# A change to a kernel

A Trainium2 kernel in raw Bass. Each change is traced through the code before it is run; then its result is given, and at the end why.

## The inputs

The reference program's inputs, by name, type and shape:

~~~text
x: float32 [6250, 256]
src: int32 [100000]
dst: int32 [100000]
L0_gnn_w0: float32 [256, 256]
L0_gnn_w1: float32 [256, 256]
L0_mix_Wq: float32 [256, 256]
L0_mix_Wkv: float32 [512, 256]
L0_mix_Wproj: float32 [256, 256]
L0_mix_bproj: float32 [256]
L0_ffn_W_gat: float32 [256, 16]
L0_ffn_att_src: float32 [4, 4]
L0_ffn_att_dst: float32 [4, 4]
L0_ffn_b_gat: float32 [16]
L0_ffn_ln_gamma: float32 [16]
L0_ffn_ln_beta: float32 [16]
L0_ffn_W1: float32 [4, 256, 512]
L0_ffn_b1: float32 [4, 512]
L0_ffn_W2: float32 [4, 512, 256]
L0_ffn_b2: float32 [4, 256]
L0_ffn_edge_index: int32 [2, 131072]
~~~

## The kernel

This version passes the check below. Parts that the changes do not touch are left out, as marked.

~~~python
# ... lines 1 to 8 stand in the diff
BANK = 512
N, D = 6250, 256
NB = -(-N // P)
TAIL = N - (NB - 1) * P
NPAD = NB * P
C = D // P
HEAD = 32
EPS = 1e-5
NE, F = 4, 512
FC = F // P
GH, GC = 4, 4
HW = GH * GC
ROW = HW + GH
# ... lines 22 to 39 stand in the diff
        self.tensor, self.words, self.at = tensor, words, 0
    def take(self, n, dtype=F32):
        words = n if dtype in (F32, I32) else -(-n // 2)
        a = self.at
        self.at += words
        assert self.at <= self.words, (self.at, self.words)
        ap = self.tensor[:, a:a + words]
        return ap if dtype is F32 else ap.bitcast(dtype)[:, 0:n]
class Steps:
    def __init__(self, eng, sem):
        self.eng, self.sem, self.base, self.k, self.turn = eng, sem, 0, 0, None
    def value(self):
        return self.base + self.k if self.turn is None else self.turn + (self.base + self.k)
    def did(self, ins):
        ins.then_inc(self.sem, 1)
        self.k += 1
    def settle(self):
        self.eng.wait_ge(self.sem, self.value())
    def do(self, ins):
        self.did(ins)
        self.settle()
    def enter(self, i, per_turn):
        self.base, self.k, self.turn = self.base + self.k, 0, i * per_turn
    def leave(self, turns, per_turn):
        assert self.k == per_turn, (self.k, per_turn)
        self.base, self.k, self.turn = self.base + turns * per_turn, 0, None
def layer(nc, io):
    ctx = ExitStack()
    with ctx:
        sem_names = []
        def sem(name):
            sem_names.append(name)
            return ctx.enter_context(nc.semaphore(name))
        def sb(name, cols, dtype=F32, rows=P):
            return ctx.enter_context(nc.sbuf_tensor(name, [rows, cols], dtype))
        msg_d = nc.dram_tensor("messages", (NPAD, D), F32, kind="Internal").ap()
        q_d = nc.dram_tensor("q_t", (P, C * NPAD), F32, kind="Internal").ap()
        xt_d = nc.dram_tensor("x2n_t", (P, C * NPAD), F32, kind="Internal").ap()
        row_d = nc.dram_tensor("gat_rows", (NPAD, ROW), F32, kind="Internal").ap()
# ... lines 79 to 93 stand in the diff
        w2 = ffn.take(NE * FC * D)
        xt3 = ffn.take(2 * C * P)
        hT = ffn.take(2 * F)
        outb = ffn.take(D)
# ... lines 98 to 110 stand in the diff
        ident = sb("ident", P)
        ident_b = sb("ident_b", P, BF16)
        ident_big = sb("ident_big", P, BF16)
        ones = sb("ones", P)
        ones16 = sb("ones16", 1, F16)
        before = sb("before", P)
        headmask = sb("headmask", P)
        cnt, off, til, cumt, base, totf = (sb(n, NB) for n in ("cnt", "off", "til", "cumt", "base", "totf"))
        tot = sb("tot", NB, I32)
# ... lines 120 to 141 stand in the diff
        xn2, xnT2 = ga.take(D), ga.take(D)
        hrow = ga.take(NB * ROW)
        ad_tmp = ga.take(NB * HW)
        dm = ga.take(NB * 2 * GH)
        rg = ga.take(G * ROW)
        st_gat = ga.take(G, I32)
# ... lines 148 to 176 stand in the diff
        kexp_ready, v_ready, k_ready, qexp_ready, q_ready = (sem(n) for n in (
            "kexp_ready", "v_ready", "k_ready", "qexp_ready", "q_ready"))
        msg_ready, msg_stored, msg_free, q_stored, q_free = (sem(n) for n in (
            "msg_ready", "msg_stored", "msg_free", "q_stored", "q_free"))
        ctx_used, ctx_done = sem("ctx_used"), sem("ctx_done")
        ctx_masked, cp_psum, cp_ready = sem("ctx_masked"), sem("cp_psum"), sem("cp_ready")
        q_back, den_psum, qn_ready, at_psum, at_added = (sem(n) for n in (
            "q_back", "den_psum", "qn_ready", "at_psum", "at_added"))
        conv_staged = sem("conv_staged")
        row_in = [sem(f"row_in{k}") for k in range(G)]
        conv_oh, conv_psum, conv_added = sem("conv_oh"), sem("conv_psum"), sem("conv_added")
        x2_ready = sem("x2_ready")
        xn2_ready, xt2_psum, xt2_ready, xt2_stored, xt2_free, h_psum = (sem(n) for n in (
# ... lines 190 to 203 left out
        def hold(eng, s, value):
            eng.wait_ge(s, value)
            eng.sem_inc(marks, 1)
        def columns(engine, row, at, n, most):
            return nc.values_load_multi_w_load_instructions(
                row[0:1, bass.ds(at, n)], engines=[engine], min_val=0, max_val=most,
                skip_runtime_bounds_check_because="they are columns of blocks, below the last block by construction")[1]
# ... lines 211 to 213 left out
        def _(sp):
            def load_edges(g):
                t, s = io["edges"][g]
                for dst, src in ((tg, t), (sr, s)):
                    sp.dma_start(dst[0:g.full, 0:g.T],
                                 src[0:g.full * g.T].rearrange("(p t) -> p t", t=g.T)).then_inc(edges_in[g], 16)
                    if g.rest:
                        sp.dma_start(dst[g.full:g.full + 1, 0:g.rest],
                                     src[g.full * g.T:g.E].rearrange("(p t) -> p t", t=g.rest)
                                     ).then_inc(edges_in[g], 16)
            sp.wait_ge(pads_set[CONV], 2)
# ... lines 225 to 228 left out
            sp.dma_start(x_sb[0:TAIL, (NB - 1) * D:], io["x"][(NB - 1) * P:N, :]).then_inc(x_in, 16)
# ... lines 230 to 233 left out
            for dst, src in ((w_kv, "WkvT"), (w_q, "WqT"), (w_p, "WprojT")):
                sp.dma_start(dst.rearrange("p (c n) -> p c n", c=C), io[src].rearrange(chunked, p=P)).then_inc(w_in, 16)
            sp.dma_start(bp_row[:], io["bproj"].rearrange("(a n) -> a n", a=1)).then_inc(w_in, 16)
            sp.dma_start(b1_col[:], io["b1T"]).then_inc(small_in, 16)
# ... lines 238 to 243 stand in the diff
                hold(sp, msg_ready, t + 2)
                sp.dma_start(msg_d[bass.ds(t * P, P), :], msgb).then_inc(msg_stored, 16)
                hold(sp, q_ready, t + 2)
                sp.dma_start(q_dv[:, :, bass.ds(t * P, P)], qq.rearrange("p (c n) -> p c n", c=C)).then_inc(q_stored, 16)
                hold(sp, msg_stored, t * 16 + 16)
                sp.sem_inc(msg_free, 1)
                hold(sp, q_stored, t * 16 + 16)
                sp.sem_inc(q_free, 1)
# ... lines 252 to 259 stand in the diff
            with sp.Fori(0, NB) as t:
                hold(sp, xt2_ready, t + 1)
                sp.dma_start(xt_dv[:, :, bass.ds(t * P, P)], xnT2.rearrange("p (c n) -> p c n", c=C)).then_inc(xt2_stored, 16)
                hold(sp, xt2_stored, t * 16 + 16)
                sp.sem_inc(xt2_free, 1)
            sp.wait_ge(hrow_ready, 1)
            sp.dma_start(row_d.rearrange("(t p) r -> p t r", p=P), hrow.rearrange("p (t r) -> p t r", r=ROW)).then_inc(hrow_stored, 16)
            sp.wait_ge(m_ready, GAT.NT // HALF)
            sp.dma_start(w1.rearrange("p (c n) -> p c n", c=C), io["W1"].rearrange(chunked, p=P)).then_inc(ffn_in, 16)
            sp.dma_start(w2.rearrange("p (c n) -> p c n", c=NE * FC), io["W2"].rearrange(chunked, p=P)).then_inc(ffn_in, 16)
# ... lines 270 to 272 left out
            sp.sem_inc(out_free, 1)
# ... lines 274 to 285 left out
        def _(pool):
            gp = nc.gpsimd
# ... lines 288 to 305 left out
            gp.tensor_scalar(ident_big[:], ident[:], BIG, None, ALU.mult).then_inc(const_ready, 1)
            for h in range(P // HEAD):
                pool.wait_ge(const_ready, 11 + h)
                gp.memset(headmask[h * HEAD:(h + 1) * HEAD, h * HEAD:(h + 1) * HEAD], 1.0).then_inc(const_ready, 1)
            pool.wait_ge(const_ready, 11 + P // HEAD)
            for g in (CONV, GAT):
                gp.memset(idx[g][:], 0).then_inc(const_ready, 1)
                gp.memset(dlo[g][:], -1.0).then_inc(const_ready, 1)
            def gather(g, table, width, dest, stage, staged, arrived):
                with pool.Fori(0, g.NT // G) as i:
                    for k in range(G):
                        if k % HALF == 0:
                            hold(pool, staged, i * 2 + (k // HALF + 1))
                        gp.indirect_dma_start(
# ... lines 320 to 325 stand in the diff
            gather(GAT, row_d, ROW, rg, st_gat, gat_staged, gat_in)
        @block.vector
        def _(dve):
# ... lines 329 to 411 stand in the diff
                for a, w in g.chunks:
                    do(V.tensor_scalar(tmp[:, 0:w], idx[g][:, a:a + w], 255, None, ALU.bitwise_and))
                    do(V.tensor_scalar(dlo[g][:, a:a + w], tmp[:, 0:w], -1.0, None, ALU.add))
# ... lines 415 to 421 stand in the diff
                st.leave(NB, 1)
                st.settle()
                me, mo, ve, vo = dve_s[:, :, 1], dve_s[:, :, 4], dve_s[:, :, 2], dve_s[:, :, 5]
# ... lines 425 to 431 left out
                V.tensor_tensor(var[:], st2[:], st1[:], ALU.add).then_inc(var_ready[n], 1)
                dve.wait_ge(std_ready[n], 1)
                do(V.reciprocal(rstd[:], st2[:]))
            def normalise(out, t):
# ... lines 436 to 464 stand in the diff
                do(V.tensor_scalar(ks[:, c * P:(c + 1) * P], headmask[:], ps[:, 6, 256 + c:257 + c], None, ALU.mult))
            V.memset(signal_word[:], 0.0).then_inc(ctx_masked, 1)
            dve.wait_ge(cp_psum, 1)
            V.tensor_copy(cpw[:, 0:D], ps[:, 3, 0:D]).then_inc(cp_ready, 1)
# ... lines 469 to 501 stand in the diff
                dve.wait_ge(xt2_psum, t + 1)
                normalise(xn2, t).then_inc(xn2_ready, 1)
            dve.wait_ge(h_psum, NB)
# ... lines 505 to 520 left out
            with dve.Fori(0, GAT.NT // G) as i:
                ats = columns(DVE, dm_at, i * G, G, dm_most)
                for k in range(G + 1):
# ... lines 524 to 527 left out
                    if k:
                        j = k - 1
                        m4 = mx[:, (j % 4) * GH:(j % 4 + 1) * GH]
                        dst = dm[:, bass.ds(ats[j] + GH, GH)]
# ... lines 532 to 548 left out
            def onehots(par, first):
# ... lines 550 to 605 left out
            do(V.memset(hrow[:, 0:NB * NE], 0.0))
            for e in range(NE):
                for j in range(NE):
# ... lines 609 to 615 stand in the diff
            do(V.reciprocal(st1[:], st1[:]))
            do(V.tensor_tensor(g3, g3, st1[:].rearrange("p (t a) -> p t a", a=1).broadcast_to((P, NB, NE)), ALU.mult))
            dve.sem_inc(y_taken, 2)
            with dve.Fori(0, NB) as t:
                hold(dve, out_free, t + 1)
                for e in range(NE):
                    dve.wait_ge(y_psum, t * NE + (e + 3))
                    if e:
                        dve.wait_ge(y_taken, t * NE + (e + 2))
                    V.scalar_tensor_tensor(outb, ps[:, 6 + e % 2, 0:D], gate[:, bass.ds(t * NE + e, 1)],
                                           outb if e else nodes(x_sb, t), ALU.mult, ALU.add).then_inc(y_taken, 1)
        @block.scalar
        def _(act):
            A = nc.scalar.activation
# ... lines 630 to 637 left out
            def take_block(t, last=False):
                act.wait_ge(kv_psum, t + 1)
                act.wait_ge(ctx_used, t + 1)
                A(kexp, ps[:, 5, 0:D], ACT.Exp).then_inc(kexp_ready, 1)
                A(vv, ps[:, 5, D:2 * D], ACT.Copy).then_inc(v_ready, 1)
# ... lines 643 to 645 left out
                A(msgb, ps[:, 4, D:2 * D], ACT.Copy).then_inc(msg_ready, 1)
                act.wait_ge(q_psum, t + 1)
                A(qexp, ps[:, 7, 0:D], ACT.Exp).then_inc(qexp_ready, 1)
                if not last:
                    take_xt(t + 2)
# ... lines 651 to 666 stand in the diff
                act.wait_ge(xt2_free, t + 1)
                A(xnT2, ps[:, 3, 0:D], ACT.Copy).then_inc(xt2_ready, 1)
            act.wait_ge(hrow_ready, 1)
# ... lines 670 to 673 left out
            with act.Fori(0, GAT.NT // G) as i:
                for h in range(2):
# ... lines 676 to 679 left out
                    act.wait_ge(max_psum, i * G + (h + 1) * HALF)
# ... lines 681 to 695 left out
            with act.Fori(0, NB) as t:
                for e in range(NE):
                    act.wait_ge(hid_psum, t * NE + (e + 1))
                    act.wait_ge(y_psum, t * NE + (e + 1))
                    for c in range(FC):
                        ins = A(hT[:, (e % 2) * F + c * P:(e % 2) * F + (c + 1) * P],
# ... lines 702 to 704 left out
        def _(pe):
            M = nc.tensor.matmul
            def transposed(src):
                for c in range(C):
                    ins = nc.tensor.transpose(ps[:, 3, c * P:(c + 1) * P], src[:, c * P:(c + 1) * P], ident[:])
                return ins
            def chunks(out, left, right):
                for c in range(C):
                    ins = M(out, left[c], right[c], start=(c == 0), stop=(c == C - 1))
                return ins
            def cut(ap, w):
                return [ap[:, c * w:(c + 1) * w] for c in range(C)]
# ... lines 717 to 748 stand in the diff
            pe.wait_ge(sorts[CONV]["block_known"], 1)
            M(ps[:, 6, :], zero16[:], iota_t[:, 0:BANK], start=True, stop=False, skip_group_check=True)
            pe.sem_inc(ctx_used, 1)
            pe.wait_ge(xn_ready, 1)
            transposed(xn).then_inc(xt_psum, 1)
            def project(t, rows_, last=False):
                pe.wait_ge(xt_ready, t + 1)
                chunks(ps[:, 5, :], cut(xnT, P), cut(w_kv, 512)).then_inc(kv_psum, 1)
                pe.wait_ge(msg_ready, t + 1)
                chunks(ps[:, 4, :], cut(xnT, P), cut(w_wk, 512)).then_inc(w_psum, 1)
                pe.wait_ge(q_ready, t + 1)
                for o in range(C):
                    ins = chunks(ps[:, 7, o * P:(o + 1) * P],
# ... lines 762 to 768 left out
                for c in range(C):
                    one = slice(c * P, (c + 1) * P)
                    M(ps[:, 6, c * P:(c + 1) * P], vv[0:rows_, one], kk[0:rows_, one], start=False, stop=last,
                      skip_group_check=True)
                    ins = M(ps[:, 6, 256 + c:257 + c], kk[0:rows_, one], ones[0:rows_, 0:1], start=False, stop=last,
                            skip_group_check=True)
                ins.then_inc(ctx_used, 1)
            pe.sem_inc(msg_ready, 1)
            pe.sem_inc(q_ready, 1)
            with pe.Fori(0, NB - 1) as t:
                project(t, P)
# ... lines 780 to 811 stand in the diff
            with pe.Fori(0, NB) as t:
                pe.wait_ge(xn2_ready, t + 1)
                transposed(xn2).then_inc(xt2_psum, 1)
                pe.wait_ge(xt2_ready, t + 1)
                out = flat[:, bass.ds(t * HW, HW)]
                chunks(out, cut(xnT2, P), cut(w_g, HW)).then_inc(h_psum, 1)
# ... lines 818 to 820 left out
            pe.sem_inc(max_psum, G)
            four = ident_big[:].rearrange("p (a n) -> p a n", a=1).broadcast_to((P, GH, P))
            with pe.Fori(0, GAT.NT // G) as i:
                for k in range(G):
                    bank = 4 + k % 4
# ... lines 826 to 830 left out
                    for h in range(GH):
                        s1 = sbf[:, k * GH + h:k * GH + h + 1].broadcast_to((P, P))
                        ins = M(ps[:, bank, h * P:(h + 1) * P], s1, ident_b[:], start=False, stop=(h == GH - 1))
# ... lines 834 to 836 left out
            def turn_onehots(b, par):
                pe.wait_ge(oh_ready, b * HALF + HALF)
                for k in range(HALF):
                    ins = nc.tensor.transpose(ps[:, 4 + k // 4, (k % 4) * P:(k % 4 + 1) * P],
                                              ohf[par][:, k * P:(k + 1) * P], ident[:])
                ins.then_inc(ohT_psum, 1)
            def fetch_targets(b):
                ats = columns(PE, dm_at, b * HALF, HALF, dm_most)
                pe.wait_ge(ohT_ready, b + 1)
                for k in range(HALF):
                    ins = M(ps[:, 6, k * 2 * GH:(k + 1) * 2 * GH], ohT[:, k * P:(k + 1) * P],
                            dm[:, bass.ds(ats[k], 2 * GH)], start=True, stop=True)
                ins.then_inc(dm_psum, 1)
            def sum_messages(b, par):
                ats = columns(PE, sum_at, b * HALF, HALF, sum_most)
                pe.wait_ge(m_ready, b + 1)
                for k in range(HALF):
                    ins = M(flat[:, bass.ds(ats[k], ROW)], ohf[par][:, k * P:(k + 1) * P],
# ... lines 855 to 872 left out
            def hidden(e, par):
                for f in range(FC):
                    at = e * F + f * P
# ... lines 876 to 932 left out
~~~

## The check

Each version is built for the chip and then run in the instruction-level simulator with its race detector on. The run must end, and the outputs must be finite and agree with the reference within bounds. A version can fail by a data race, a semaphore race, a deadlock, NaN or inf, wrong values, a read of memory that it has not written, or a refusal by the build. The simulator fills memory that was never written with NaN and refuses most reads of bytes that still belong to an earlier tile.

## Change 1, to the kernel above

~~~diff
--- before.py
+++ after.py
@@ -1,8 +1,8 @@
 from contextlib import ExitStack
 import concourse.bass as bass
 from concourse import mybir
-F32, I32, F16, BF16, U16 = (mybir.dt.float32, mybir.dt.int32, mybir.dt.float16, mybir.dt.bfloat16,
-                            mybir.dt.uint16)
+F32, I32, I16, F16, BF16, U16 = (mybir.dt.float32, mybir.dt.int32, mybir.dt.int16, mybir.dt.float16,
+                                 mybir.dt.bfloat16, mybir.dt.uint16)
 DVE, PE = mybir.EngineType.DVE, mybir.EngineType.PE
 ALU, ACT, AX = mybir.AluOpType, mybir.ActivationFunctionType, mybir.AxisListType
 P = 128
@@ -22,18 +22,22 @@
 G = 16
 BIG = 1e30
 HALF = 8
+RING = 4
 PER_BANK = 25
 class Graph:
-    def __init__(self, edges):
+    def __init__(self, edges, turns):
         self.E = edges
-        self.T = 2 * -(-edges // (2 * P))
+        self.turns = turns
+        self.per_turn = 2 * -(-edges // (2 * P * turns))
+        self.T = self.per_turn * turns
         most = (edges + NB * (P - 1)) // P
         self.NT = -(-most // G) * G
         self.chunks = [(a, min(BANK, self.NT - a)) for a in range(0, self.NT, BANK)]
         self.full = edges // self.T
         self.rest = edges - self.full * self.T
 CONSTS = 9 + 2 + P // HEAD + 4
-CONV, GAT = Graph(100000), Graph(131072)
+CONV = Graph(100000, NB)
+GAT = Graph(131072, CONV.NT // G)
 TM, NTM = max(CONV.T, GAT.T), max(CONV.NT, GAT.NT)
 class Carve:
     def __init__(self, tensor, words):
@@ -79,15 +83,20 @@
         q_dv = q_d.rearrange("p (c n) -> p c n", c=C)
         xt_dv = xt_d.rearrange("p (c n) -> p c n", c=C)
         x_sb = sb("x_sb", NB * D)
-        arena_words = max(NB * D + 9 * TM + NTM, GAT.NT * ROW)
+        sort_words = 3 * TM + TM // 2 + NTM + TM + (3 * (CONV.T + GAT.T)) // 2 + 2 * (CONV.T + GAT.T)
+        arena_words = max(NB * D + sort_words, GAT.NT * ROW)
         arena_t = sb("arena", arena_words)
         arena = Carve(arena_t, arena_words)
         acc = arena.take(NB * D)
         tg, sr, tmp = (arena.take(TM, I32) for _ in range(3))
-        bk, oh = arena.take(TM, F16), arena.take(TM, F16)
+        oh = arena.take(TM, F16)
         cum = arena.take(NTM)
-        pos, slo, shi = (arena.take(TM) for _ in range(3))
-        hi, lo = arena.take(TM), arena.take(TM)
+        pos = arena.take(TM)
+        bk = {g: arena.take(g.T, F16) for g in (CONV, GAT)}
+        slo = {g: arena.take(g.T, F16) for g in (CONV, GAT)}
+        shi = {g: arena.take(g.T, F16) for g in (CONV, GAT)}
+        hi = {g: arena.take(g.T) for g in (CONV, GAT)}
+        lo = {g: arena.take(g.T) for g in (CONV, GAT)}
         rows_all = arena_t[:, 0:GAT.NT * ROW]
         ffn = Carve(arena_t, arena_words)
         w1 = ffn.take(C * NE * F)
@@ -98,13 +107,14 @@
         b2_row = ffn.take(NE * D)[0:1, :]
         idx = {CONV: sb("conv_idx", CONV.NT + G, I32), GAT: sb("gat_idx", GAT.NT + G, I32)}
         dlo = {CONV: sb("conv_dlo", CONV.NT + G, F16), GAT: sb("gat_dlo", GAT.NT + G, F16)}
-        conv_at = sb("conv_at", CONV.NT, I32, 1)
-        dm_at = sb("dm_at", GAT.NT, I32, 1)
-        sum_at = sb("sum_at", GAT.NT, I32, 1)
+        conv_at = sb("conv_at", CONV.NT + 1, I16, 1)
+        dm_at = sb("dm_at", GAT.NT, I16, 1)
+        sum_at = sb("sum_at", GAT.NT, I16, 1)
         iota_t = sb("iota_t", NTM, F16)
-        slot1h = [sb(f"slot1h{k}", NTM, F16) for k in range(2)]
-        put_hi = [sb(f"put_hi{k}", P, F16) for k in range(2)]
-        put_lo = [sb(f"put_lo{k}", P, F16) for k in range(2)]
+        slot1h = [sb(f"slot1h{k}", NTM, F16) for k in range(RING)]
+        lo1h = [sb(f"lo1h{k}", P, F16) for k in range(RING)]
+        put_hi = [sb(f"put_hi{k}", P, F16) for k in range(RING)]
+        put_lo = [sb(f"put_lo{k}", P, F16) for k in range(RING)]
         iota_p = sb("iota_p", P, F16)
         iota_b = sb("iota_b", 64)
         zero16 = sb("zero16", P, F16)
@@ -120,22 +130,25 @@
         bcol = sb("bcol", 1)
         cmpb = slot1h[0]
         signal_word = sb("signal_word", 1)
-        stat = sb("stat", NB * 6)
+        stat = cum[:, 0:NB * 6]
         mean, var, rstd, st1, st2 = (sb(n, NB) for n in ("mean", "var", "rstd", "st1", "st2"))
-        shared_words = 7040
+        shared_words = 6416
         shared_t = sb("shared", shared_words)
         ph = Carve(shared_t, shared_words)
+        xn, kk, qexp = (ph.take(D) for _ in range(3))
+        ks = ph.take(C * P)
+        cpw = ph.take(C * D)
+        bp_row = ph.take(D)[0:1, :]
+        cv = Carve(shared_t, shared_words)
+        cv.at = ph.at
         w_wk = ph.take(C * 512)
         w_kv = ph.take(C * 512)
         w_q = ph.take(C * D)
         w_p = ph.take(C * D)
-        xn, xnT, kexp, kk, vv, qexp, qq, msgb = (ph.take(D) for _ in range(8))
-        ks, cbt = ph.take(C * P), ph.take(C * P)
-        cpw = ph.take(C * D)
-        bp_row = ph.take(D)[0:1, :]
-        cv = Carve(shared_t, shared_words)
+        xnT, kexp, vv, qq, msgb = (ph.take(D) for _ in range(5))
+        cbt = ph.take(C * P)
         rows = cv.take(G * D)
-        oh1 = [cv.take(P) for _ in range(2)]
+        oh1 = [cv.take(P) for _ in range(RING)]
         st_conv = cv.take(G, I32)
         ga = Carve(shared_t, shared_words)
         w_g = ga.take(C * HW)
@@ -148,29 +161,31 @@
         sbf = ga.take(G * GH, BF16)
         nohb = [ga.take(P, BF16) for _ in range(4)]
         mx = ga.take(4 * GH)
-        ohf = [ga.take(HALF * P) for _ in range(2)]
-        ohT = ga.take(HALF * P)
+        ga_one = Carve(arena_t, arena_words)
+        ga_one.at = GAT.NT * ROW
+        ohf = [ga_one.take(HALF * P) for _ in range(2)]
+        ohT = ga_one.take(HALF * P)
         zz, ee = ga.take(HALF * GH), ga.take(HALF * GH)
         msg = ga.take(HALF * ROW)
         den = ga.take(NB * GH)
         eself = ga.take(NB * GH)
         b1_col = sb("b1_col", NE * FC)
         smalls = sb("smalls", 5 * HW)
-        gate = sb("gate", NB * NE)
+        gate = ga.take(NB * NE)
         ps = ctx.enter_context(nc.psum_tensor("ps", [P, 8, BANK], F32))
         def nodes(ap, t, w=D):
             return ap[:, bass.ds(t * w, w)]
         const_ready = sem("const_ready")
         edges_in = {CONV: sem("conv_edges_in"), GAT: sem("gat_edges_in")}
-        pads_set = {CONV: sem("conv_pads_set")}
+        pads_set = {CONV: sem("conv_pads_set"), GAT: sem("gat_pads_set")}
         x_in, w_in, wg_in, ffn_in, small_in = (sem(n) for n in ("x_in", "w_in", "wg_in", "ffn_in", "small_in"))
         x_pad = sem("x_pad")
         dve_step, act_step, marks = sem("dve_step"), sem("act_step"), sem("marks")
         sorts = {}
         for g, nm in ((CONV, "conv"), (GAT, "gat")):
             sorts[g] = {k: sem(f"{nm}_{k}") for k in
-                        ("counted", "prefix", "based", "basecol", "compared", "blocks", "block_known",
-                         "onehots", "placed", "sorted")}
+                        ("unpacked", "counted", "prefix", "based", "basecol", "compared", "blocks",
+                         "block_known", "onehots", "puts", "placed", "sorted")}
         var_ready, std_ready = [sem("var1"), sem("var2")], [sem("std1"), sem("std2")]
         xn_ready, xt_psum, xt_ready = sem("xn_ready"), sem("xt_psum"), sem("xt_ready")
         kv_psum, w_psum, q_psum = sem("kv_psum"), sem("w_psum"), sem("q_psum")
@@ -238,6 +253,8 @@
             for k, name in enumerate(("att_src", "att_dst", "b_gat", "gamma", "beta")):
                 src = io[name].rearrange("(a n) -> a n", a=1).broadcast_to((P, HW))
                 sp.dma_start(smalls[:, k * HW:(k + 1) * HW], src).then_inc(small_in, 16)
+            sp.wait_ge(pads_set[GAT], 2)
+            load_edges(GAT)
             sp.sem_inc(msg_free, 1)
             sp.sem_inc(q_free, 1)
             with sp.Fori(0, NB) as t:
@@ -252,8 +269,7 @@
             with sp.Fori(0, NB) as t:
                 hold(sp, qn_ready, t + 1)
                 sp.dma_start(qexp.rearrange("p (c n) -> p c n", c=C), q_dv[:, :, bass.ds(t * P, P)]).then_inc(q_back, 16)
-            sp.wait_ge(sorts[CONV]["sorted"], 1)
-            load_edges(GAT)
+                hold(sp, q_back, t * 16 + 16)
             sp.wait_ge(x2_ready, 1)
             sp.dma_start(w_g.rearrange("p (c n) -> p c n", c=C), io["W_gat"].rearrange(chunked, p=P)).then_inc(wg_in, 16)
             sp.sem_inc(xt2_free, 1)
@@ -320,6 +336,9 @@
                             out=dest[:, k * width:(k + 1) * width], out_offset=None, in_=table,
                             in_offset=bass.IndirectOffsetOnAxis(ap=stage[:, k:k + 1], axis=0),
                         ).then_inc(arrived[k], 16)
+            pool.wait_ge(sorts[CONV]["unpacked"], 1)
+            gp.memset(tg[:], 8191).then_inc(pads_set[GAT], 1)
+            gp.memset(sr[:], 0).then_inc(pads_set[GAT], 1)
             pool.wait_ge(msg_stored, 16 * NB)
             gather(CONV, msg_d, D, rows, st_conv, conv_staged, row_in)
             pool.wait_ge(hrow_stored, 16)
@@ -329,83 +348,83 @@
             V = nc.vector
             st = Steps(dve, dve_step)
             do = st.do
-            def sort_prepare(g):
-                s, T, NT = sorts[g], g.T, g.NT
-                tg_, sr_, tmp_, bk_, oh_ = tg[:, 0:T], sr[:, 0:T], tmp[:, 0:T], bk[:, 0:T], oh[:, 0:T]
-                cum_, pos_, slo_, shi_, hi_, lo_ = (a[:, 0:T] for a in (cum, pos, slo, shi, hi, lo))
+            def unpack_edges(g):
+                s, T = sorts[g], g.T
+                tg_, sr_, tmp_, cum_ = (a[:, 0:T] for a in (tg, sr, tmp, cum))
                 dve.wait_ge(edges_in[g], 64 if g.rest else 32)
                 do(V.tensor_scalar(tmp_, tg_, 7, None, ALU.logical_shift_right))
-                do(V.tensor_copy(bk_, tmp_))
+                do(V.tensor_copy(bk[g], tmp_))
                 do(V.tensor_scalar(tg_, tg_, P - 1, None, ALU.bitwise_and))
-                do(V.tensor_scalar(lo_, tg_, 1.0, 1 / 2048, ALU.add, ALU.mult))
+                do(V.tensor_scalar(lo[g], tg_, 1.0, 1 / 2048, ALU.add, ALU.mult))
                 do(V.tensor_scalar(sr_, sr_, float(N - 1), None, ALU.min))
                 do(V.tensor_scalar(tmp_, sr_, 7, None, ALU.bitwise_and))
                 do(V.tensor_scalar(cum_, tmp_, 256 / 2048, None, ALU.mult))
-                do(V.tensor_tensor(lo_, lo_, cum_, ALU.add))
+                do(V.tensor_tensor(lo[g], lo[g], cum_, ALU.add))
                 do(V.tensor_scalar(tmp_, sr_, 3, None, ALU.logical_shift_right))
-                do(V.tensor_copy(hi_, tmp_))
-                do(V.memset(pos_, 0.0))
-                with dve.Fori(0, NB) as b:
-                    st.enter(b, 1)
-                    st.settle()
-                    st.did(V.tensor_scalar(oh_, bk_, iota_b[:, bass.ds(b, 1)], 0.0, ALU.is_equal, ALU.add,
-                                           accum_out=cnt[:, bass.ds(b, 1)]))
-                st.leave(NB, 1)
-                st.settle()
+                V.tensor_copy(hi[g], tmp_).then_inc(s["unpacked"], 1)
+            def count_block(g, b):
+                st.did(V.tensor_scalar(oh[:, 0:g.T], bk[g], iota_b[:, bass.ds(b, 1)], 0.0, ALU.is_equal, ALU.add,
+                                       accum_out=cnt[:, bass.ds(b, 1)]))
+            def block_offsets(g):
+                s = sorts[g]
                 V.tensor_copy(off[:], cnt[:]).then_inc(s["counted"], 1)
                 dve.wait_ge(s["prefix"], 1)
-                do(V.tensor_scalar(tot[:], ps[:, 6, 64:64 + NB], 127.0, None, ALU.add))
+                do(V.tensor_scalar(tot[:], ps[:, 2, 64:64 + NB], 127.0, None, ALU.add))
                 do(V.tensor_scalar(tot[:], tot[:], 7, None, ALU.logical_shift_right))
                 do(V.tensor_copy(til[:], tot[:]))
                 do(V.tensor_tensor_scan(cumt[:], til[:], til[:], 0.0, ALU.add, ALU.max))
                 do(V.tensor_tensor(base[:], cumt[:], til[:], ALU.subtract))
-                V.scalar_tensor_tensor(off[:], base[:], float(P), ps[:, 6, 0:NB], ALU.mult, ALU.add
+                V.scalar_tensor_tensor(off[:], base[:], float(P), ps[:, 2, 0:NB], ALU.mult, ALU.add
                                        ).then_inc(s["based"], 1)
                 dve.wait_ge(s["based"], 1)
-                with dve.Fori(0, NB) as b:
-                    st.enter(b, 3)
-                    st.settle()
-                    do(V.tensor_scalar(oh_, bk_, iota_b[:, bass.ds(b, 1)], None, ALU.is_equal))
-                    st.did(V.tensor_tensor_scan(cum_, oh_, oh_, off[:, bass.ds(b, 1)], ALU.add, ALU.max))
-                    hold(dve, dve_step, st.value())
-                    st.did(V.copy_predicated(pos_, oh_.bitcast(U16), cum_))
-                st.leave(NB, 3)
-                st.settle()
-                do(V.tensor_scalar(tmp_, pos_, -1.0, None, ALU.add))
-                do(V.tensor_scalar(tg_, tmp_, P - 1, None, ALU.bitwise_and))
-                do(V.tensor_copy(slo_, tg_))
-                do(V.tensor_scalar(tmp_, tmp_, 7, None, ALU.arith_shift_right))
-                do(V.tensor_copy(shi_, tmp_))
                 dve.wait_ge(s["basecol"], 1)
-                do(V.tensor_copy(bcol[0:NB, :], ps[0:NB, 6, 128:129]))
-                V.tensor_scalar(cmpb[0:NB, 0:NT], iota_t[0:NB, 0:NT], bcol[0:NB, :], None, ALU.is_ge
+                do(V.tensor_copy(bcol[0:NB, :], ps[0:NB, 2, 128:129]))
+                V.tensor_scalar(cmpb[0:NB, 0:g.NT], iota_t[0:NB, 0:g.NT], bcol[0:NB, :], None, ALU.is_ge
                                 ).then_inc(s["compared"], 1)
                 dve.wait_ge(s["blocks"], 1)
                 for q, (a, w) in enumerate(g.chunks):
-                    blk = ps[0:1, q, 0:w]
+                    blk = ps[0:1, 3 + q, 0:w]
                     if g is CONV:
-                        do(V.tensor_scalar(conv_at[:, a:a + w], blk, -1.0, float(D), ALU.add, ALU.mult))
+                        do(V.tensor_scalar(conv_at[:, a + 1:a + 1 + w], blk, -1.0, float(D), ALU.add, ALU.mult))
                     else:
                         do(V.tensor_scalar(dm_at[:, a:a + w], blk, -1.0, float(2 * GH), ALU.add, ALU.mult))
-                        do(V.tensor_scalar(sum_at[:, a:a + w], blk, float(PER_BANK), float(BANK - PER_BANK * ROW),
+                        do(V.tensor_scalar(cum[0:1, 0:w], blk, float(PER_BANK), float(BANK - PER_BANK * ROW),
                                            ALU.is_gt, ALU.mult))
-                        do(V.tensor_scalar(cum[0:1, 0:w], blk, -1.0, float(ROW), ALU.add, ALU.mult))
-                        do(V.tensor_tensor(sum_at[:, a:a + w], sum_at[:, a:a + w], cum[0:1, 0:w], ALU.add))
+                        do(V.tensor_scalar(tmp[0:1, 0:w], blk, -1.0, float(ROW), ALU.add, ALU.mult))
+                        do(V.tensor_tensor(sum_at[:, a:a + w], cum[0:1, 0:w], tmp[0:1, 0:w], ALU.add))
+                if g is CONV:
+                    do(V.memset(conv_at[:, 0:1], 0))
                 V.memset(signal_word[:], 0.0).then_inc(s["block_known"], 1)
-            def sort_place(g):
+                do(V.memset(pos[:], 0.0))
+            def slots_of_block(g, b):
+                oh_, cum_, pos_ = oh[:, 0:g.T], cum[:, 0:g.T], pos[:, 0:g.T]
+                st.did(V.tensor_scalar(oh_, bk[g], iota_b[:, bass.ds(b, 1)], None, ALU.is_equal))
+                yield
+                st.settle()
+                st.did(V.tensor_tensor_scan(cum_, oh_, oh_, off[:, bass.ds(b, 1)], ALU.add, ALU.max))
+                yield
+                hold(dve, dve_step, st.value())
+                st.did(V.copy_predicated(pos_, oh_.bitcast(U16), cum_))
+                yield
+            def split_slots(g):
+                T = g.T
+                st.settle()
+                do(V.tensor_scalar(tmp[:, 0:T], pos[:, 0:T], -1.0, None, ALU.add))
+                do(V.tensor_scalar(tg[:, 0:T], tmp[:, 0:T], P - 1, None, ALU.bitwise_and))
+                do(V.tensor_copy(slo[g], tg[:, 0:T]))
+                do(V.tensor_scalar(tmp[:, 0:T], tmp[:, 0:T], 7, None, ALU.arith_shift_right))
+                do(V.tensor_copy(shi[g], tmp[:, 0:T]))
+            def place_column(g, n, k):
                 s = sorts[g]
-                dve.wait_ge(s["block_known"], 1)
-                with dve.Fori(0, g.T // 2) as i:
-                    for k in range(2):
-                        col = bass.ds(i * 2 + k, 1)
-                        dve.wait_ge(s["placed"], i * 2 + (k + 1))
-                        V.tensor_scalar(slot1h[k][:, 0:g.NT], iota_t[:, 0:g.NT], shi[:, col], None,
-                                        ALU.is_equal).then_inc(s["onehots"], 1)
-                        V.tensor_scalar(put_hi[k][:], iota_p[:], slo[:, col], hi[:, col], ALU.is_equal,
-                                        ALU.mult).then_inc(s["onehots"], 1)
-                        V.tensor_scalar(put_lo[k][:], iota_p[:], slo[:, col], lo[:, col], ALU.is_equal,
-                                        ALU.mult).then_inc(s["onehots"], 1)
-                dve.wait_ge(s["placed"], g.T + 3)
+                col = bass.ds(n + k, 1)
+                dve.wait_ge(s["placed"], n + (k + 1))
+                V.tensor_scalar(slot1h[k % RING][:, 0:g.NT], iota_t[:, 0:g.NT], shi[g][:, col], None,
+                                ALU.is_equal).then_inc(s["onehots"], 1)
+                V.tensor_scalar(lo1h[k % RING][:], iota_p[:], slo[g][:, col], None, ALU.is_equal
+                                ).then_inc(s["onehots"], 1)
+            def take_sorted(g):
+                s = sorts[g]
+                dve.wait_ge(s["placed"], g.T + RING + 1)
                 for q, (a, w) in enumerate(g.chunks):
                     do(V.tensor_scalar(cum[:, a:a + w], ps[:, q, 0:w], 2048.0, None, ALU.mult))
                 do(V.tensor_copy(idx[g][:, 0:g.NT], cum[:, 0:g.NT]))
@@ -415,7 +434,7 @@
                 V.tensor_scalar(idx[g][:, 0:g.NT], idx[g][:, 0:g.NT], 8, None, ALU.logical_shift_right
                                 ).then_inc(s["sorted"], 1)
             def layernorm_stats(n):
-                dve_s = stat[:].rearrange("p (t s) -> p t s", s=6)
+                dve_s = stat.rearrange("p (t s) -> p t s", s=6)
                 with dve.Fori(0, NB) as t:
                     st.enter(t, 1)
                     st.did(V.bn_stats(stat[:, bass.ds(t * 6, 6)], nodes(x_sb, t)))
@@ -436,29 +455,43 @@
                 return V.tensor_scalar(out, nodes(x_sb, t), mean[:, bass.ds(t, 1)], rstd[:, bass.ds(t, 1)],
                                        ALU.subtract, ALU.mult)
             dve.wait_ge(const_ready, CONSTS)
-            sort_prepare(CONV)
+            unpack_edges(CONV)
+            with dve.Fori(0, NB) as b:
+                st.enter(b, 1)
+                st.settle()
+                count_block(CONV, b)
+            st.leave(NB, 1)
+            st.settle()
+            block_offsets(CONV)
             dve.wait_ge(x_in, 32)
             layernorm_stats(0)
+            unpack_edges(GAT)
+            dve.wait_ge(sorts[GAT]["unpacked"], 1)
             normalise(xn, 0).then_inc(xn_ready, 1)
             def elu_parts(t, last=False):
                 if not last:
                     dve.wait_ge(xt_psum, t + 1)
                     normalise(xn, t + 1).then_inc(xn_ready, 1)
+                for _ in slots_of_block(CONV, t):
+                    pass
+                st.settle()
                 dve.wait_ge(kexp_ready, t + 1)
                 do(V.tensor_scalar(kexp, kexp, 1.0, None, ALU.min))
                 dve.wait_ge(ctx_used, t + 1)
                 dve.wait_ge(v_ready, t + 1)
                 V.scalar_tensor_tensor(kk, ps[:, 5, 0:D], 0.0, kexp, ALU.max, ALU.add).then_inc(k_ready, 1)
+                count_block(GAT, t)
                 dve.wait_ge(qexp_ready, t + 1)
                 do(V.tensor_scalar(qexp, qexp, 1.0, None, ALU.min))
                 dve.wait_ge(q_free, t + 1)
                 V.scalar_tensor_tensor(qq, ps[:, 7, 0:D], 0.0, qexp, ALU.max, ALU.add).then_inc(q_ready, 1)
             with dve.Fori(0, NB - 1) as t:
-                st.enter(t, 2)
+                st.enter(t, 6)
                 elu_parts(t)
-            st.leave(NB - 1, 2)
+            st.leave(NB - 1, 6)
             elu_parts(NB - 1, last=True)
-            sort_place(CONV)
+            split_slots(CONV)
+            block_offsets(GAT)
             dve.wait_ge(ctx_done, 1)
             for c in range(C):
                 do(V.tensor_tensor(cbt[:, c * P:(c + 1) * P], ps[:, 6, c * P:(c + 1) * P], headmask[:], ALU.mult))
@@ -469,33 +502,60 @@
             V.tensor_copy(cpw[:, D:], ps[:, 7, 0:D]).then_inc(cp_ready, 1)
             dve.sem_inc(qn_ready, 1)
             with dve.Fori(0, NB) as t:
-                st.enter(t, 2)
-                dve.wait_ge(den_psum, t + 1)
-                do(V.tensor_scalar(xn, ps[:, 5, 0:D], 1e-6, None, ALU.max))
-                do(V.reciprocal(xn, xn))
-                dve.wait_ge(q_back, t * 16 + 16)
-                V.tensor_tensor(kk, qexp, xn, ALU.mult).then_inc(qn_ready, 1)
-                dve.wait_ge(at_psum, t + 1)
-                V.tensor_tensor(nodes(x_sb, t), nodes(x_sb, t), ps[:, 4, 0:D], ALU.add).then_inc(at_added, 1)
+                st.enter(t, 3)
+                slots = slots_of_block(GAT, t)
+                for k in range(CONV.per_turn):
+                    place_column(CONV, t * CONV.per_turn, k)
+                    if k in (1, 6, 11):
+                        next(slots)
+            st.leave(NB, 3)
+            take_sorted(CONV)
+            split_slots(GAT)
+            dve.wait_ge(msg_stored, 16 * NB)
+            dve.wait_ge(q_stored, 16 * NB)
+            dve.sem_inc(conv_added, RING - 1)
+            dve.sem_inc(at_added, 1)
+            def conv_onehot(i, k):
+                dve.wait_ge(conv_psum, i * G + (k + 1))
+                V.tensor_scalar(oh1[k % RING], iota_p[:], dlo[CONV][:, bass.ds(i * G + k, 1)], None,
+                                ALU.is_equal).then_inc(conv_oh, 1)
+            def conv_add(i, k, at):
+                dst = acc[:, bass.ds(at, D)]
+                dve.wait_ge(conv_psum, i * G + (k + 1 + RING))
+                dve.wait_ge(conv_added, i * G + (k + RING))
+                V.tensor_tensor(dst, dst, ps[:, 4 + k % RING, 0:D], ALU.add).then_inc(conv_added, 1)
+            def conv_turn(i, attention):
+                ats = columns(DVE, conv_at, i * G, G, (NB - 1) * D)
+                sorted_ = 0
+                for k in range(G):
+                    conv_onehot(i, k + 2)
+                    while sorted_ < GAT.per_turn * (k + 1) // G:
+                        place_column(GAT, i * GAT.per_turn, sorted_)
+                        sorted_ += 1
+                    conv_add(i, k - 1, ats[k])
+                    if attention and k == 6:
+                        dve.wait_ge(den_psum, i + 1)
+                        do(V.tensor_scalar(xn, ps[:, 3, 0:D], 1e-6, None, ALU.max))
+                        do(V.reciprocal(xn, xn))
+                        dve.wait_ge(q_back, i * 16 + 16)
+                        V.tensor_tensor(kk, qexp, xn, ALU.mult).then_inc(qn_ready, 1)
+                    if attention and k == 14:
+                        dve.wait_ge(at_psum, i + 1)
+                        V.tensor_tensor(nodes(x_sb, i), nodes(x_sb, i), ps[:, 3, 0:D], ALU.add).then_inc(at_added, 1)
+            conv_onehot(0, 0)
+            conv_onehot(0, 1)
+            with dve.Fori(0, NB) as i:
+                st.enter(i, 2)
+                conv_turn(i, True)
             st.leave(NB, 2)
-            dve.sem_inc(conv_added, 2)
-            with dve.Fori(0, CONV.NT // G) as i:
-                ats = columns(DVE, conv_at, i * G, G, (NB - 1) * D)
-                for k in range(G + 1):
-                    if k < G:
-                        dve.wait_ge(conv_psum, i * G + (k + 1))
-                        V.tensor_scalar(oh1[k % 2], iota_p[:], dlo[CONV][:, bass.ds(i * G + k, 1)], None,
-                                        ALU.is_equal).then_inc(conv_oh, 1)
-                    if k:
-                        j = k - 1
-                        dst = acc[:, bass.ds(ats[j], D)]
-                        dve.wait_ge(conv_psum, i * G + (j + 3))
-                        dve.wait_ge(conv_added, i * G + (j + 2))
-                        V.tensor_tensor(dst, dst, ps[:, 4 + j % 2, 0:D], ALU.add).then_inc(conv_added, 1)
-            dve.wait_ge(conv_added, CONV.NT + 2)
+            with dve.Fori(NB, GAT.turns) as i:
+                conv_turn(i, False)
+            last_at = columns(DVE, conv_at, CONV.NT, 1, (NB - 1) * D)
+            conv_add(0, CONV.NT - 1, last_at[0])
+            dve.wait_ge(conv_added, CONV.NT + RING)
+            dve.wait_ge(at_added, NB + 1)
             V.scalar_tensor_tensor(x_sb[:], acc, 0.0, x_sb[:], ALU.max, ALU.add).then_inc(x2_ready, 1)
-            sort_prepare(GAT)
-            sort_place(GAT)
+            take_sorted(GAT)
             dve.wait_ge(x2_ready, 1)
             layernorm_stats(1)
             with dve.Fori(0, NB) as t:
@@ -609,7 +669,7 @@
                     if j != e:
                         do(V.tensor_tensor(st2[:], den3[:, :, j], den3[:, :, e], ALU.is_ge if j < e else ALU.is_gt))
                         do(V.tensor_tensor(rank[:, :, e], rank[:, :, e], st2[:], ALU.add))
-            g3 = gate[:].rearrange("p (t e) -> p t e", e=NE)
+            g3 = gate.rearrange("p (t e) -> p t e", e=NE)
             dve.wait_ge(gate_e, 1)
             do(V.scalar_tensor_tensor(g3, rank, 2.0, ex3, ALU.is_lt, ALU.mult))
             do(V.tensor_reduce(st1[:], g3, AX.X, ALU.add))
@@ -651,16 +711,29 @@
             with act.Fori(0, NB - 1) as t:
                 take_block(t)
             take_block(NB - 1, last=True)
-            act.wait_ge(at_added, NB)
+            def scale_column(g, n, k):
+                s = sorts[g]
+                col = bass.ds(n + k, 1)
+                hold(act, s["onehots"], n * 2 + 2 * (k + 1))
+                A(put_hi[k % RING][:], lo1h[k % RING][:], ACT.Copy, scale=hi[g][:, col])
+                A(put_lo[k % RING][:], lo1h[k % RING][:], ACT.Copy, scale=lo[g][:, col]).then_inc(s["puts"], 1)
+            with act.Fori(0, NB) as t:
+                for k in range(CONV.per_turn):
+                    scale_column(CONV, t * CONV.per_turn, k)
+            act.wait_ge(cp_ready, 2)
+            act.wait_ge(q_stored, 16 * NB)
             act.wait_ge(sorts[CONV]["sorted"], 1)
             def stage(st_, g, h, at, staged):
                 A(st_[:, h * HALF:(h + 1) * HALF], idx[g][:, bass.ds(at, HALF)], ACT.Copy).then_inc(staged, 1)
             for h in range(2):
                 stage(st_conv, CONV, h, h * HALF, conv_staged)
-            with act.Fori(0, CONV.NT // G) as i:
-                for h in range(2):
-                    hold(act, conv_psum, i * G + ((h + 1) * HALF + 2))
-                    stage(st_conv, CONV, h, i * G + (G + h * HALF), conv_staged)
+            with act.Fori(0, GAT.turns) as i:
+                for k in range(GAT.per_turn):
+                    scale_column(GAT, i * GAT.per_turn, k)
+                    for h in range(2):
+                        if k == (h + 1) * GAT.per_turn // 2 - 1:
+                            hold(act, conv_psum, i * G + ((h + 1) * HALF + RING))
+                            stage(st_conv, CONV, h, i * G + (G + h * HALF), conv_staged)
             std(1)
             with act.Fori(0, NB) as t:
                 act.wait_ge(xt2_psum, t + 2)
@@ -717,32 +790,31 @@
             def sort_offsets(g):
                 s = sorts[g]
                 pe.wait_ge(s["counted"], 1)
-                M(ps[:, 6, 0:NB], before[:], cnt[:], start=True, stop=True)
-                M(ps[:, 6, 64:64 + NB], ones[:], cnt[:], start=True, stop=True).then_inc(s["prefix"], 1)
+                M(ps[:, 2, 0:NB], before[:], cnt[:], start=True, stop=True)
+                M(ps[:, 2, 64:64 + NB], ones[:], cnt[:], start=True, stop=True).then_inc(s["prefix"], 1)
                 pe.wait_ge(s["based"], 1)
-                M(ps[0:NB, 6, 128:129], base[0:1, :], ones[0:1, 0:1], start=True, stop=True).then_inc(s["basecol"], 1)
+                M(ps[0:NB, 2, 128:129], base[0:1, :], ones[0:1, 0:1], start=True, stop=True).then_inc(s["basecol"], 1)
                 pe.wait_ge(s["compared"], 1)
                 for q, (a, w) in enumerate(g.chunks):
-                    ins = M(ps[0:1, q, 0:w], ones16[0:NB, 0:1], cmpb[0:NB, a:a + w], start=True, stop=True)
+                    ins = M(ps[0:1, 3 + q, 0:w], ones16[0:NB, 0:1], cmpb[0:NB, a:a + w], start=True, stop=True)
                 ins.then_inc(s["blocks"], 1)
-            def clear(bank, w, **kw):
+            def clear(bank, w):
                 return M(ps[:, bank, 0:w], zero16[:], iota_t[:, 0:w], start=True, stop=False, skip_group_check=True)
-            def sort_place(g):
-                s = sorts[g]
-                pe.wait_ge(s["block_known"], 1)
-                pe.sem_inc(s["placed"], 2)
+            def sort_begin(g):
+                pe.sem_inc(sorts[g]["placed"], RING)
                 for q, (a, w) in enumerate(g.chunks):
                     clear(q, w)
-                with pe.Fori(0, g.T // 2) as i:
-                    for k in range(2):
-                        pe.wait_ge(s["onehots"], i * 6 + 3 * (k + 1))
-                        for put in (put_hi[k], put_lo[k]):
-                            for q, (a, w) in enumerate(g.chunks):
-                                ins = M(ps[:, q, 0:w], put[:], slot1h[k][:, a:a + w], start=False, stop=False,
-                                        skip_group_check=True)
-                        ins.then_inc(s["placed"], 1)
+            def place_column(g, n, k):
+                s = sorts[g]
+                pe.wait_ge(s["puts"], n + (k + 1))
+                for put in (put_hi[k % RING], put_lo[k % RING]):
+                    for q, (a, w) in enumerate(g.chunks):
+                        ins = M(ps[:, q, 0:w], put[:], slot1h[k % RING][:, a:a + w], start=False, stop=False,
+                                skip_group_check=True)
+                ins.then_inc(s["placed"], 1)
+            def sort_end(g):
                 M(ps[:, 0, 0:1], zero16[:], iota_t[:, 0:1], start=False, stop=True,
-                  skip_group_check=True).then_inc(s["placed"], 1)
+                  skip_group_check=True).then_inc(sorts[g]["placed"], 1)
             pe.wait_ge(const_ready, CONSTS)
             sort_offsets(CONV)
             pe.wait_ge(w_in, 16 * 6)
@@ -780,32 +852,50 @@
             project(NB - 1, TAIL, last=True)
             pe.wait_ge(ctx_used, NB + 1)
             pe.sem_inc(ctx_done, 1)
-            sort_place(CONV)
+            sort_offsets(GAT)
             pe.wait_ge(ctx_masked, 1)
             M(ps[:, 3, 0:D], cbt[:, 0:P], w_p[:, 0:D], start=True, stop=True)
             M(ps[:, 7, 0:D], cbt[:, P:2 * P], w_p[:, D:2 * D], start=True, stop=True).then_inc(cp_psum, 1)
+            sort_begin(CONV)
+            with pe.Fori(0, NB) as t:
+                for k in range(CONV.per_turn):
+                    place_column(CONV, t * CONV.per_turn, k)
+            sort_end(CONV)
             pe.wait_ge(cp_ready, 2)
-            with pe.Fori(0, NB) as t:
-                pe.wait_ge(q_back, t * 16 + 16)
-                for c in range(C):
-                    ins = M(ps[:, 5, c * P:(c + 1) * P], ks[:, c * P:(c + 1) * P], qexp[:, c * P:(c + 1) * P],
-                            start=True, stop=True)
-                ins.then_inc(den_psum, 1)
-                pe.wait_ge(qn_ready, t + 2)
-                for c in range(C):
-                    M(ps[:, 4, 0:D], kk[:, c * P:(c + 1) * P], cpw[:, c * D:(c + 1) * D], start=(c == 0), stop=False)
-                M(ps[:, 4, 0:D], ones[0:1, :], bp_row[:], start=False, stop=True).then_inc(at_psum, 1)
-            pe.wait_ge(at_added, NB)
-            pe.sem_inc(conv_psum, 2)
-            with pe.Fori(0, CONV.NT // G) as i:
+            pe.wait_ge(sorts[CONV]["sorted"], 1)
+            sort_begin(GAT)
+            M(ps[:, 4 + RING - 1, 0:D], zero16[:], iota_t[:, 0:D], start=True, stop=True).then_inc(conv_psum, 1)
+            pe.sem_inc(conv_psum, RING - 1)
+            def conv_turn(i, attention):
+                sorted_ = 0
                 for k in range(G):
                     pe.wait_ge(conv_oh, i * G + (k + 1))
                     pe.wait_ge(row_in[k], i * 16 + 16)
                     pe.wait_ge(conv_added, i * G + (k + 1))
-                    M(ps[:, 4 + k % 2, 0:D], oh1[k % 2], rows[:, k * D:(k + 1) * D], start=True,
+                    M(ps[:, 4 + k % RING, 0:D], oh1[k % RING], rows[:, k * D:(k + 1) * D], start=True,
                       stop=True).then_inc(conv_psum, 1)
-            sort_offsets(GAT)
-            sort_place(GAT)
+                    if attention and k == 1:
+                        pe.wait_ge(q_back, i * 16 + 16)
+                        pe.wait_ge(at_added, i + 1)
+                        for c in range(C):
+                            ins = M(ps[:, 3, c * P:(c + 1) * P], ks[:, c * P:(c + 1) * P],
+                                    qexp[:, c * P:(c + 1) * P], start=True, stop=True)
+                        ins.then_inc(den_psum, 1)
+                    if attention and k == 9:
+                        pe.wait_ge(qn_ready, i + 2)
+                        for c in range(C):
+                            M(ps[:, 3, 0:D], kk[:, c * P:(c + 1) * P], cpw[:, c * D:(c + 1) * D], start=(c == 0),
+                              stop=False)
+                        M(ps[:, 3, 0:D], ones[0:1, :], bp_row[:], start=False, stop=True).then_inc(at_psum, 1)
+                    while sorted_ < GAT.per_turn * (k + 1) // G:
+                        place_column(GAT, i * GAT.per_turn, sorted_)
+                        sorted_ += 1
+            with pe.Fori(0, NB) as i:
+                conv_turn(i, True)
+            with pe.Fori(NB, GAT.turns) as i:
+                conv_turn(i, False)
+            sort_end(GAT)
+            pe.wait_ge(sorts[GAT]["sorted"], 1)
             flat = ps[:, 0:2, :].rearrange("p b n -> p (b n)")
             pe.wait_ge(wg_in, 16)
             pe.sem_inc(xt2_psum, 1)
~~~

### Trace

1. Hunks in order.
 - I16 and RING=4 are added, and Graph takes turns.
 - The arena is re-carved: bk, slo, shi, hi, lo per graph, with F16 slots.
 - The index rows become I16, and conv_at is shifted by one.
 - Rings of four: slot1h, lo1h, put_hi, put_lo, oh1.
 - stat moves into cum, and gate into shared. ohf and ohT move behind rows_all, and shared shrinks to 6416.
 - New semaphores: unpacked, puts, pads_set[GAT].
 - SP loads GAT edges early and holds q_back. Pool pads GAT.
 - DVE splits the sort into pieces and interleaves them. ACT makes put_hi/put_lo. PE offsets use bank 2 and banks 3+q, attention uses bank 3, and conv uses banks 4..7.

2. Sizes. NB=49, TAIL=106. CONV: per_turn=2*ceil(100000/12544)=16, T=784, NT=832, full=127, rest=432. GAT: turns=52, per_turn=2*ceil(131072/13312)=20, T=1040, NT=1072, full=126, rest=32. Both per_turn values divide by RING. GAT chunks are 512, 512, 48, so banks 0..2.

3. Does everything fit?
 - Arena: 12544 + (3120+520+1072+1040+2736+3648=12136) = 24680 words. ga_one ends at 21440+3072=24512, inside it.
 - Shared: the fixed part is 1792. cv ends at 1792+4096+512+16=6416 exactly, and ph ends at 6400.
 - SBUF bytes: x_sb 50176, arena 98720, shared 25664 (174560); idx 7744, dlo 3872 (186176); I16 rows 5954 (192130); iota_t 2144, slot1h 8576, lo1h 1024, puts 2048 (205922); iota_p/iota_b/zero16 768, constants 2562 (209252); NB-wide tensors 12*196=2352, bcol and signal 8 (211612); b1_col 64, smalls 320 (211996).
 - The Trainium skill gives about 208 KiB, 212992 bytes. Rounding each tensor to 32 bytes adds about 452, giving 212448. It fits, narrowly.

4. Are the new dtypes legal and exact? conv_at reaches 48*256=12288, inside int16. shi reaches 1071 and slo 127, exact in F16. The [P,1] scalar in F16 stands alone in its instruction; the Trainium skill (VectorE scalar operands) says such a scalar is read at its own dtype, and only pairs must share one. hi and lo go to ACT as fp32 scale. lo*2048 is at most 7*256+128, exact in F16. Whether a register load accepts int16 rows is not shown and stays a residual risk.

5. Pads: `gp.memset(tg[:], 8191)` gives block 63, outside 0..48. pos stays 0, so slot -1 gives shi=-1, matching nothing. Pool waits on "unpacked", signalled by the last DVE instruction after tg and sr are read. SP waits for pads_set 2, then DVE waits for 64. No cycle.

6. elu_parts step count: slots 3, kexp 1, count_block 1, qexp 1 = 6, matching enter(t, 6). oh is rewritten by count_block only after st.settle(). The next turn's oh write follows the qexp settle, which covers count_block. off still holds CONV offsets until block_offsets(GAT), after split_slots has settled.

7. block_offsets(GAT): do banks 3, 4, 5 have pending readers? PE writes them after "compared", which DVE issues after waiting for qexp_ready NB. ACT reads bank 4 before qexp, and DVE has read bank 5 by then. The ctx sum in bank 6 is untouched, since offsets moved to bank 2. Closed.

8. CONV placing. Column c: DVE waits placed>=c+1, initial 4, so column c-4 has been multiplied. ACT waits onehots 2(c+1), PE waits puts c+1. The ring reuse of slot1h, lo1h and put_* follows transitively. slots_of_block: k=1 of the next turn overwrites oh, read by the copy at k=11; waiting placed>=16(t+1)+1 proves column 16t+12, issued after the copy. take_sorted waits 784+5: 4 initial, 784 columns, 1 end. Exact.

9. Overlays: rows covers w_*, xnT, kexp, vv, qq. ACT waits cp_ready 2 and q_stored 16*NB before staging, and Pool waits msg_stored. oh1 covers msgb and cbt; DVE waits msg_stored, and cp_psum is past. qexp, xn, kk, ks, cpw and bp_row lie below 1792. Closed.

10. Conv ring. conv_psum starts at 1+3=4, conv_added at 3. conv_onehot for c needs conv_psum>=c+1, so matmul c-4 has finished. The first conv_add (k=-1) waits 4, which needs the zero matmul, and reads bank 7, which it zeroed; conv_at[0]=0. Middle: PE column c waits conv_added>=c+1, so c-2 adds including the dummy, hence column c-4 is added and its bank is free. Last: conv_add(0,831) waits 836 and 835, available as 4+832 and 3+832. The final wait of 836 equals 3+833. ats[k] is column 16i+k-1 through the shift.

11. Question: is the initialisation a semaphore race? `M(...).then_inc(conv_psum, 1)` is followed by `pe.sem_inc(conv_psum, RING - 1)`. The PSUM page warns that a sequencer increment may pass an unfinished matmul. The early waits for 1, 2 and 3 can then be met by different increments. The data are safe, because the first bank 7 read needs all four and oh1 has no previous user. Whether the detector calls two increments of one engine unordered cannot be settled from the lines. This remains the main doubt.

12. Deadlock in conv_turn. ACT column 9 is made at DVE k=7; then ACT holds for i*16+12, met by matmul k=7. PE column 9 comes after matmul 7, and column 10 after matmul 8. ACT column 19 precedes the hold for i*16+20, met by matmul 15. DVE k=6 needs den_psum from PE k=1; PE k=9 needs qn_ready i+2 from DVE k=6; DVE k=14 needs at_psum from PE k=9. All run forward.

13. Attention bank 3: PE waits at_added>=i+1 with initial 1, so the former sum has been read. The product overwrites the denominators only after qn_ready. SP refills qexp only after qn_ready t+2, and kk is rewritten after at_psum. enter(i, 2) matches two do calls.

14. GAT end: placed 1040+5, then "sorted", before PE touches flat. gate, w_g and hrow overlay shared after x2_ready, behind conv_added and at_added waits. ohf covers old hi/lo words only after placing ended. stat in cum is written after settled reads.

15. Weighing: no certain fault was found. The riskiest new access is the four-bank ring read `ps[:, 4 + k % RING, 0:D]`, closed by `dve.wait_ge(conv_psum, i * G + (k + 1 + RING))`. Residual doubts are the paired conv_psum increments, the int16 register load and the narrow SBUF margin. The forecast is a pass.

Verdict before the run: it passes the check (chance of passing: 68 in 100).

### Result

The version failed with a semaphore race.

~~~text
SemaphoreRace: DVE (I-1012) waits for semaphore $186 conv_psum >= 1, which can be met by PE (I-4307) (incremented it to 1) and also by PE (I-4308) (incremented it to 4): on hardware the wait may pass after either.
~~~

## Trying a fix

Step 11 of the trace named this pair: the zero matmul (PE I-4307, to 1) and the sequencer increment (I-4308, to 4) both satisfy DVE's `conv_psum >= 1`. A repair can order them; issuing the increment first also keeps the count of 4 dependent on the matmul.

~~~diff
--- before.py
+++ after.py
@@ -865,6 +865,6 @@
             pe.wait_ge(sorts[CONV]["sorted"], 1)
             sort_begin(GAT)
+            pe.sem_inc(conv_psum, RING - 1)
             M(ps[:, 4 + RING - 1, 0:D], zero16[:], iota_t[:, 0:D], start=True, stop=True).then_inc(conv_psum, 1)
-            pe.sem_inc(conv_psum, RING - 1)
             def conv_turn(i, attention):
                 sorted_ = 0
~~~

The sequencer increment now gives 3 before the matmul is issued, so the waits for 1, 2 and 3 have one source, and the matmul supplies 4 before the first read of bank 7. Later matmuls follow in queue order, and every total stays the same. The other seeds, of `placed`, `conv_added` and `at_added`, already precede their engine increments. The remaining risk is a second fault hidden behind this one, in the int16 index loads or the overlays. Chance of passing: 74 in 100.

The patched version passed the check.

The run confirms that with the increment issued first the semaphore race is gone and no later fault shows in the check (it was not run on a chip). The patch cures the fault: it fixes which increment meets the wait, adds no wait, and gives up neither an overlap nor a part of the change. The other printed seeds already stand before the engine increments on their semaphores, so no other place needs mending.

## Why change 1 failed

The deciding rule: a wait must not be one that either of two unordered increments can meet. The check's message states it, and the PSUM page of the Trainium skill gives the mechanism: the sequencer waits for dispatch of a matmul, not for its completion. Before the change `pe.sem_inc(conv_psum, 2)` was issued ahead of every matmul that increments `conv_psum`.

On a chip the early wait looks harmless. The waits for 1 and 2 precede writes of `oh1[0]` and `oh1[1]`, which have no earlier conv reader. DVE itself has waited for `msg_stored` and `q_stored` before them. The first read of bank 7 waits for 0 - 1 + 1 + 4 = 4, which needs both increments in any order. No printed wait on `conv_psum` therefore reads wrong data, so only the checker objects (not run on a chip).

The trace in hindsight. Step 11 found the exact pair and quoted the PSUM page's warning, then left it with "cannot be settled from the lines". Step 15 turned that into a pass. Safe data does not answer a rule about which increment meets a wait, and step 11 had just written that the waits "can then be met by different increments". The old kernel showed the contrast: its `pe.sem_inc(conv_psum, 2)` stood with no engine increment in flight on `conv_psum`, after `pe.wait_ge(at_added, NB)`.

Step 11 also says the waits for 1, 2 and 3 are all exposed. That is false for 2 and 3: whether the value goes 0 to 1 to 4 or 0 to 3 to 4, it is the `sem_inc` of 3 that first reaches them. Only the wait for 1 can be met by either increment.

The int16 register loads and the narrow SBUF margin, the other doubts of step 15, did not stop the patched version from passing. Step 14 speaks of gate, w_g and hrow only as behind waits, without walking the left-out lines; that part stays unproved by the trace.

To carry over. When a semaphore is primed by both an engine instruction's `then_inc` and a `sem_inc` on the same queue, look for a wait on a value that either increment alone can supply. Where there is one, put the `sem_inc` first or separate the two by a wait or an explicit drain; if they stay unordered, the check fails even where the data are safe. A wait whose value needs both increments is not exposed by their order.
